# A change to a kernel

A Trainium2 kernel in raw Bass. Each change is traced through the code before it is run; then its result is given, and at the end why.

## The inputs

From the reference program:

~~~python
kernel_name = 'mk_gnn_resnorm_d1_gnn_r8_53576c'
_drawn_inputs = setup_inputs
def setup_inputs(seed: int=0):
    np.random.seed(seed)
    _w = jnp.asarray
    def _rec_inputs():
        import jax
        import jax.numpy as jnp
        _gk = jax.random.key(seed)
        x = -0.0003713 + 1 * jax.random.normal(jax.random.fold_in(_gk, 1), (6250, 128), jnp.float32)
        src = jax.random.randint(jax.random.fold_in(_gk, 2), (200000,), 0, 6250, jnp.int32)
        dst = jnp.minimum((6250 * jax.random.uniform(jax.random.fold_in(_gk, 3), (200000,)) ** 2.0).astype(jnp.int32), 49999)
        _o = jnp.argsort(dst, stable=True)
        src = src[_o]
        dst = dst[_o]
        edge_attr_128 = 2.93046e-05 + 1.00006 * jax.random.normal(jax.random.fold_in(_gk, 12), (200000, 128), jnp.float32)
        return (x, src, dst, edge_attr_128)
    x, src, dst, edge_attr_128 = _rec_inputs()
    def _L0_gnn_setup():
        import jax, jax.numpy as jnp
        import numpy as np
        N = 12500
        E = 80000
        V_IN = 128
        U_IN = 64
        HID = 128
        B = 128
        key = jax.random.key(seed)
        ks = jax.random.split(key, 9)
        x = jax.random.normal(ks[0], (N, V_IN), dtype=jnp.float32)
        edge_index = jax.random.randint(ks[1], (2, E), 0, N, dtype=jnp.int64)
        edge_attr = jax.random.normal(ks[2], (E, HID), dtype=jnp.float32)
        u = jax.random.normal(ks[3], (B, U_IN), dtype=jnp.float32)
        batch = jnp.sort(jax.random.randint(ks[4], (N,), 0, B, dtype=jnp.int64))
        fan_in1 = V_IN + HID + U_IN
        W1 = jax.random.normal(ks[5], (fan_in1, HID), dtype=jnp.float32) / np.sqrt(fan_in1)
        b1 = jnp.zeros((HID,), dtype=jnp.float32)
        W2 = jax.random.normal(ks[6], (HID, HID), dtype=jnp.float32) / np.sqrt(HID)
        b2 = jnp.zeros((HID,), dtype=jnp.float32)
        return {'x': x, 'edge_index': edge_index, 'edge_attr': edge_attr, 'u': u, 'batch': batch, 'W1': W1, 'b1': b1, 'W2': W2, 'b2': b2}
    _L0_gnn_all = _L0_gnn_setup()
    _L0_gnn_in = {k: v for k, v in _L0_gnn_all.items() if k in ('u', 'W1', 'b1', 'W2', 'b2')}
    del _L0_gnn_all
    return {'x': x, 'src': src, 'dst': dst, 'edge_attr_128': edge_attr_128, 'L0_gnn_u': _L0_gnn_in['u'], 'L0_gnn_W1': _L0_gnn_in['W1'], 'L0_gnn_b1': _L0_gnn_in['b1'], 'L0_gnn_W2': _L0_gnn_in['W2'], 'L0_gnn_b2': _L0_gnn_in['b2']}
def setup_inputs(seed=0):
    import zlib
    import numpy as np
    out = dict(_drawn_inputs(seed))
    spreads = {'L0_gnn_b1': (0.0, 0.1), 'L0_gnn_b2': (0.0, 0.1)}
    factors = {}
    for name, (base, spread) in spreads.items():
        noise = np.random.default_rng([zlib.crc32(name.encode()), seed]).standard_normal(out[name].shape)
        drawn = base * np.exp(spread * noise) if base else spread * noise
        out[name] = jnp.asarray(drawn.astype(out[name].dtype))
    for name, factor in factors.items():
        out[name] = (out[name] * factor).astype(out[name].dtype)
    return out
~~~

## The kernel

This version passes the check below. Parts that the changes do not touch are left out, as marked.

~~~python
import concourse.bass as bass
from concourse import mybir
from contextlib import ExitStack
F32 = mybir.dt.float32
I32 = mybir.dt.int32
ALU = mybir.AluOpType
ACT = mybir.ActivationFunctionType
AX = mybir.AxisListType
P = 128
EPS = 1e-5
RUN = 6
HALVES = 2
HALF = P // HALVES
WIN = HALF * RUN
SPAN = 32
TILES = P // SPAN
WINS = TILES * HALVES
RUNS = TILES * RUN
STEP = WINS * WIN
COLS = 224
DENSE_COLS = 128
ROWS = 4
BLOCK = P * ROWS
LAP = 5
SLOTS = LAP
HOTS = LAP
AHEAD = 3
SETS = (0, 1, 0, 1, 2)
DENSE_LAP = 6
DENSE = DENSE_LAP * LAP
FIRST = 128
def residual_gnn_layer(nc, x, dst, edge_attr, u, w1, b1, w2, b2, out):
    nodes, feats = x.shape
    edges = edge_attr.shape[0]
    ufeats = u.shape[1]
    steps = edges // STEP
# ... lines 37 to 42 left out
    laps = steps // LAP
# ... lines 44 to 51 left out
    places = blocks + 1
    short, final = places - 2, places - 1
# ... lines 54 to 62 left out
    with ctx:
        def sb(name, shape, dt=F32):
            return ctx.enter_context(nc.sbuf_tensor(name, shape, dt))
        def pb(name, shape):
            return ctx.enter_context(nc.psum_tensor(name, shape, F32))
        def sem(name):
            return ctx.enter_context(nc.semaphore(name))
# ... lines 70 to 81 left out
        bad_count = sb("bad_count", [steps, 1])
        rest_bad = sb("rest_bad", [HALF, 2, rest_run])
        rest_bad_count = sb("rest_bad_count", [HALF, 1])
# ... lines 85 to 103 left out
        ones = sb("ones", [P, P])
# ... lines 105 to 107 left out
        agg_t = sb("agg_t", [P, width])
# ... lines 109 to 118 left out
        bias = sb("bias", [P, 1])
        b2_row = sb("b2_row", [1, feats])
        b2_all = sb("b2_all", [P, feats])
        total = sb("total", [P, places, ROWS])
        neg_mean = sb("neg_mean", [P, places, ROWS])
        neg_scaled = sb("neg_scaled", [P, places, ROWS])
        var = sb("var", [P, places, ROWS])
        var_eps = sb("var_eps", [P, places, ROWS])
        rstd = sb("rstd", [P, places, ROWS])
        scratch = sb("scratch", [P, ROWS, feats])
        eps = sb("eps", [P, ROWS])
        minus_half = sb("minus_half", [P, ROWS])
        minus_share = sb("minus_share", [P, ROWS])
        rows_ps = [pb(f"rows_ps{i}", [P, HALVES, 512]) for i in range(3)]
        cols_ps = pb("cols_ps", [P, 512])
        hid_ps = pb("hid_ps", [P, BLOCK])
        y_ps = hid_ps[:, :].rearrange("p (r f) -> p r f", r=ROWS)
# ... lines 136 to 139 left out
        bad_ps = rows_ps[2][0:1, 1, 0:1]
# ... lines 141 to 146 left out
        ident_made = sem("ident_made")
        ones_made = sem("ones_made")
        agg_zero = sem("agg_zero")
        consts_made = sem("consts_made")
        caps_made = sem("caps_made")
        dense_made = sem("dense_made")
        early_made = sem("early_made")
# ... lines 154 to 174 left out
        added = sem("added")
        x_turned = sem("x_turned")
        x_copied = sem("x_copied")
        z_ready = sem("z_ready")
        hid_done = sem("hid_done")
        hid_made = sem("hid_made")
        y_done = sem("y_done")
        z_made = sem("z_made")
        mean_made = sem("mean_made")
        neg_made = sem("neg_made")
        var_made = sem("var_made")
        eps_added = sem("eps_added")
        rstd_made = sem("rstd_made")
        normed = sem("normed")
        out_stored = sem("out_stored")
        bad_counted = sem("bad_counted")
        bad_summed = sem("bad_summed")
# ... lines 192 to 198 left out
        block = ctx.enter_context(nc.Block())
        def rows_of(i):
            return 1 if isinstance(i, int) and i == final else ROWS
        def one(tile, i):
            m = rows_of(i)
            return tile[:, bass.ds(i, 1), 0:m].rearrange("p o r -> p (o r)")
        def row(i, r):
            return z[:, bass.ds(i, 1), r, :].rearrange("p o f -> p (o f)")
        def slot_turn(t):
            return t // SLOTS + 1
        def general_if(eng):
            eng.wait_ge(plan_made, 1)
            return eng.value_load(plan[0:1, 0:1], min_val=0, max_val=1)
        weights = 7
        pieces = places + 2
        def x_landed(seq):
            turns, i = seq // places, seq % places
            return 16 * (turns * pieces + i + 1 + (2 if i >= short else 0))
        @block.sync
        def _(sp):
            def load(t):
                sp.dma_start(slots[:, t % SLOTS, :, :], edge_steps[steps - 1 - t]).then_inc(edges_in[t % SLOTS], 16)
            def store(seq):
                i = seq % places
                sp.wait_ge(normed, seq + 1)
                if i == short:
                    sp.dma_start(out_second, z[:, i, 0:ROWS - 1, :].rearrange("p r f -> p (r f)")).then_inc(out_stored, 16)
                    sp.dma_start(out_last[0:last_even, :], z[0:last_even, i, ROWS - 1, :]).then_inc(out_stored, 16)
                    sp.dma_start(out_last[last_even:last, :], z[last_even:last, i, ROWS - 1, :]).then_inc(out_stored, 16)
                elif i == final:
                    sp.dma_start(out_first, z[:, i, 0, :]).then_inc(out_stored, 16)
                else:
                    sp.dma_start(out_full[blocks - 1 - i], z[:, i, :, :].rearrange("p r f -> p (r f)")).then_inc(out_stored, 16)
            sp.dma_start(dst_int[0:steps - 1, :, :].rearrange("s w e -> s (w e)"), dst_steps[0:steps - 1, :]).then_inc(dst_in, 16)
            sp.dma_start(dst_int[steps - 1:steps, :, :].rearrange("s w e -> s (w e)"), dst_steps[steps - 1:steps, :]).then_inc(dst_in, 16)
            sp.dma_start(rest_int[:, :], dst_rest).then_inc(dst_in, 16)
            for t in range(SLOTS):
                load(t)
            for t in range(SLOTS, steps):
                sp.wait_ge(level1_done, t - SLOTS + 1)
                load(t)
                if t % LAP == LAP - 1 and t // LAP >= 3:
                    store(t // LAP - 3)
            for i in range(laps - 3, places):
                store(i)
            sp.wait_ge(out_stored, 16 * pieces)
            with sp.If(general_if(sp) < 1):
                with sp.Fori(0, chunks) as c:
                    with sp.Fori(0, steps) as s:
                        sp.wait_ge(g_added, c * (steps + 1) + s + 1)
                        sp.dma_start(slots[:, 0, :, :], edge_steps[s]).then_inc(g_edges_in, 16)
                for i in range(places, 2 * places):
                    store(i)
                sp.wait_ge(out_stored, 2 * 16 * pieces)
        @block.gpsimd
        def _(pool):
            G = nc.gpsimd
            G.iota(iota_int[:, :], [[1, BLOCK]], base=0, channel_multiplier=0).then_inc(iota_made, 1)
            G.memset(ones[:, :], 1.0).then_inc(ones_made, 1)
            pool.wait_ge(ones_made, 1)
            G.affine_select(out=ident[:, :], in_=ones[:, :], compare_op=ALU.is_equal, fill=0.0,
                            base=0, pattern=[[-1, P]], channel_multiplier=1).then_inc(ident_made, 1)
            G.iota(cap_int[:, :, :], [[-BLOCK, laps], [0, LAP]], base=(laps - 1) * BLOCK - COLS, channel_multiplier=0).then_inc(caps_made, 1)
            G.affine_select(out=dense[:, :], in_=ones[0:steps, 0:1], compare_op=ALU.is_ge, fill=0.0,
                            base=steps - 1 - DENSE, pattern=[[0, 1]], channel_multiplier=-1).then_inc(dense_made, 1)
            G.affine_select(out=early[:, :], in_=ones[0:steps, 0:1], compare_op=ALU.is_ge, fill=0.0,
                            base=-LAP, pattern=[[0, 1]], channel_multiplier=1).then_inc(early_made, 1)
            G.memset(agg_t[:, :], 0.0).then_inc(agg_zero, 1)
            G.memset(eps[:, :], EPS)
            G.memset(minus_share[:, :], -1.0 / feats)
            G.memset(minus_half[:, :], -0.5).then_inc(consts_made, 1)
            def bias_add(seq, i):
                m = rows_of(i)
                pool.wait_ge(x_turned, seq + 1)
                G.tensor_tensor(z[:, bass.ds(i, 1), 0:m, :].rearrange("p o r f -> p (o r) f"), x_rows[:, 0:m, :],
                                b2_all[:, :].unsqueeze(1).broadcast_to([P, m, feats]), ALU.add).then_inc(z_ready, 1)
            def reciprocal_deviation(seq, i):
                m = rows_of(i)
                pool.wait_ge(z_made, seq + 1)
                G.tensor_tensor(one(neg_mean, i), one(total, i), minus_share[:, 0:m], ALU.mult).then_inc(neg_made, 1)
                pool.wait_ge(var_made, seq + 1)
                G.tensor_tensor(one(var_eps, i), one(var, i), eps[:, 0:m], ALU.add).then_inc(eps_added, 1)
                pool.wait_ge(eps_added, seq + 1)
                G.tensor_tensor(one(rstd, i), one(var_eps, i), minus_half[:, 0:m], ALU.pow).then_inc(rstd_made, 1)
            pool.wait_ge(consts_made, 1)
            pool.wait_ge(b2_made, 1)
            bias_add(0, 0)
            with pool.Fori(0, short) as i:
                reciprocal_deviation(i, i)
                bias_add(i + 1, i + 1)
            reciprocal_deviation(short, short)
            bias_add(final, final)
            reciprocal_deviation(final, final)
            with pool.If(general_if(pool) < 1):
                pool.wait_ge(hid_done, places)
                G.memset(agg_t[:, :], 0.0).then_inc(agg_zero, 1)
                for i in range(places):
                    bias_add(places + i, i)
                    reciprocal_deviation(places + i, i)
        @block.scalar
        def _(act):
            A = nc.scalar
            def copy_ids(n):
                c = n % TILES
                act.wait_ge(ids_turned, n + 1)
                to = edge_node[:, ::-1, c, :] if n < TILES else edge_node[:, :, c, :]
                A.activation(to.rearrange("p s r -> p r s"), ids_ps[c], ACT.Copy).then_inc(ids_copied, 1)
            def copy_rows(t):
                i, halves = SETS[t % LAP], 1 if t >= DENSE else HALVES
                act.wait_ge(level1_done, t + 1)
                if t >= 2:
                    act.wait_ge(level2_done, t - 1)
                A.activation(rows[i][:, 0:halves, :], rows_ps[i][:, 0:halves, 0:feats], ACT.Copy).then_inc(rows_copied, 1)
            def load_x(seq):
                i = seq % places
                if seq:
                    act.wait_ge(z_ready, seq)
                if i == short:
                    act.dma_start(x_rows[:, 0:ROWS - 1, :].rearrange("p r f -> p (r f)"), x_second).then_inc(x_in, 16)
                    act.dma_start(x_rows[0:last_even, ROWS - 1, :], x_last[0:last_even, :]).then_inc(x_in, 16)
                    act.dma_start(x_rows[last_even:last, ROWS - 1, :], x_last[last_even:last, :]).then_inc(x_in, 16)
                elif i == final:
                    act.dma_start(x_rows[:, 0, :], x_first).then_inc(x_in, 16)
                else:
                    act.dma_start(x_rows[:, :, :].rearrange("p r f -> p (r f)"), x_full[blocks - 1 - i]).then_inc(x_in, 16)
            def copy_x(seq):
                i = seq % places
                m = {short: ROWS - 1, final: 1}.get(i, ROWS)
                act.wait_ge(x_turned, seq + 1)
                done = A.activation(x_t[:, 0:m * P].rearrange("f (p r) -> f r p", r=m), turn_ps[:, 0:m, :], ACT.Copy)
                if i == short:
                    done = A.activation(x_t[:, m * P:BLOCK], turn_ps[:, m, :], ACT.Copy)
                done.then_inc(x_copied, 1)
            def relu(seq):
                i = seq % places
                m = {short: ROWS - 1, final: 1}.get(i, ROWS)
                act.wait_ge(hid_done, seq + 1)
                if seq:
                    act.wait_ge(y_done, seq)
                done = A.activation(hid[:, 0:m * P].rearrange("f (r p) -> f r p", r=m),
                                    hid_ps[:, 0:m * P].rearrange("f (p r) -> f r p", r=m), ACT.Relu, bias=bias[:, :])
                if i == short:
                    done = A.activation(hid[:, m * P:BLOCK], hid_ps[:, m * P:BLOCK], ACT.Relu, bias=bias[:, :])
                done.then_inc(hid_made, 1)
            def square(seq):
                i = seq % places
                act.wait_ge(mean_made, seq + 1)
                if seq:
                    act.wait_ge(var_made, seq)
                for r in range(rows_of(i)):
                    done = A.activation(scratch[:, r, :], row(i, r), ACT.Square, scale=feats ** -0.5,
                                        bias=one(neg_scaled, i)[:, r:r + 1], accum_out=one(var, i)[:, r:r + 1])
                done.then_inc(var_made, 1)
            act.dma_start(rest_slot[:, :], edge_rest).then_inc(rest_in, 16)
            act.dma_start(w1x[:, :], w1[0:feats, :]).then_inc(w_in, 16)
            act.dma_start(w1a[:, :], w1[feats:2 * feats, :]).then_inc(w_in, 16)
            act.dma_start(w1u[:, :], w1[2 * feats:2 * feats + ufeats, :]).then_inc(w_in, 16)
            act.dma_start(w2_sb[:, :], w2).then_inc(w_in, 16)
            act.dma_start(u_col[:, :], u[0:1, :].rearrange("a c -> c a")).then_inc(w_in, 16)
            act.dma_start(b1_col[:, :], b1.rearrange("(c a) -> c a", a=1)).then_inc(w_in, 16)
            act.dma_start(b2_row[:, :], b2.rearrange("(a c) -> a c", a=1)).then_inc(w_in, 16)
            load_x(0)
            act.wait_ge(w_in, 16 * weights)
            act.wait_ge(bias_done, 1)
            A.activation(bias[:, :], hid_ps[:, 0:1], ACT.Identity, bias=b1_col[:, :]).then_inc(bias_made, 1)
            act.wait_ge(b2_done, 1)
            A.activation(b2_all[:, :], b2_ps, ACT.Copy).then_inc(b2_made, 1)
            for c in range(TILES):
                copy_ids(c)
            act.wait_ge(bias_made, 1)
            copy_rows(0)
            for t in range(steps):
                if t + 1 < steps:
                    copy_rows(t + 1)
                lap, j = t // LAP, t % LAP
                if lap == 0:
# ... lines 375 to 377 left out
                        load_x(1)
                elif j == 0:
                    relu(lap - 1)
                elif j == 2:
                    square(lap - 1)
                elif j == 3:
                    copy_x(lap)
                elif j == 4 and lap < final:
                    load_x(lap + 1)
            relu(final)
            square(final)
            with act.If(general_if(act) < 1):
                for c in range(TILES):
                    copy_ids(TILES + c)
                load_x(places)
                for i in range(places, 2 * places):
                    copy_x(i)
                    if i + 1 < 2 * places:
                        load_x(i + 1)
                    relu(i)
                    square(i)
        @block.vector
        def _(dve):
            V = nc.vector
            count = [0]
            def then(ins):
                count[0] += 1
                ins.then_inc(prep, 1)
                dve.wait_ge(prep, count[0])
# ... lines 407 to 436 left out
            def make_hot(t, j, dense_step):
                i = j % HOTS
                known = isinstance(t, int)
                if not (known and t < HOTS):
                    dve.wait_ge(level1_done, t - HOTS + 1)
                    dve.wait_ge(level2_done, t - HOTS + 1)
                V.tensor_tensor(hot[i][:, :, :],
                                edge_node[:, bass.ds(t, 1), :, :].rearrange("p o c r -> p (o c r)").unsqueeze(2).broadcast_to([P, RUNS, SPAN]),
                                iota[:, 0:SPAN].unsqueeze(1).broadcast_to([P, RUNS, SPAN]), ALU.is_equal).then_inc(hot_made, 1)
                if known and t == 0:
                    dve.wait_ge(rows_turned, 1)
                    V.tensor_copy(row_node[:, ::-1, :].rearrange("p s h -> p h s"),
                                  cols_ps[:, 0:HALVES * steps].rearrange("p (h s) -> p h s", h=HALVES)).then_inc(row_node_made, 1)
                    dve.wait_ge(row_node_made, 1)
                if dense_step:
                    V.tensor_scalar(row_hot[i][:, 0, 0:DENSE_COLS], iota[:, 0:DENSE_COLS], row_node[:, bass.ds(t, 1), 0], None,
                                    ALU.is_equal).then_inc(row_hot_made, 1)
                else:
                    V.tensor_tensor(row_hot[i][:, :, :],
                                    row_node[:, bass.ds(t, 1), :].rearrange("p o h -> p (o h)").unsqueeze(2).broadcast_to([P, HALVES, COLS]),
                                    iota[:, 0:COLS].unsqueeze(1).broadcast_to([P, HALVES, COLS]), ALU.is_equal).then_inc(row_hot_made, 1)
            def add(t, at, dense_step):
                dve.wait_ge(level2_done, t + 1)
                if not (isinstance(t, int) and t == 0):
                    dve.wait_ge(added, t)
                n = DENSE_COLS if dense_step else COLS
                cols = agg_t[:, bass.ds(at, n)]
                V.tensor_tensor(cols, cols, cols_ps[:, 0:n], ALU.add).then_inc(added, 1)
            def step_bases(t, n):
                return nc.values_load_multi_w_load_instructions(
                    bases[0:1, bass.ds(t, n)], engines=[dve.engine], min_val=0, max_val=nodes - 1,
                    skip_runtime_bounds_check_because="the vector engine keeps them in these bounds")[1]
            def residual(seq, i):
                dve.wait_ge(z_ready, seq + 1)
                dve.wait_ge(y_done, seq + 1)
                for r in range(rows_of(i)):
                    done = V.scalar_tensor_tensor(row(i, r), y_ps[:, r, :], 1.0, row(i, r), ALU.mult, ALU.add,
                                                  accum_out=one(total, i)[:, r:r + 1])
                done.then_inc(z_made, 1)
                dve.wait_ge(z_made, seq + 1)
                V.tensor_scalar(one(neg_scaled, i), one(total, i), -feats ** -1.5, None, ALU.mult).then_inc(mean_made, 1)
            def normalise(seq, i):
                dve.wait_ge(neg_made, seq + 1)
                dve.wait_ge(rstd_made, seq + 1)
                for r in range(rows_of(i)):
                    done = V.tensor_scalar(row(i, r), row(i, r), one(neg_mean, i)[:, r:r + 1], one(rstd, i)[:, r:r + 1], ALU.add, ALU.mult)
                done.then_inc(normed, 1)
            def lap_of(lap, dense_laps, between=lambda t: None):
                at = step_bases(lap * LAP, LAP)
                for j in range(LAP):
                    t = lap * LAP + j
                    if not isinstance(lap, int) or t + AHEAD < steps:
                        make_hot(t + AHEAD, j + AHEAD, dense_laps[1] if j + AHEAD >= LAP else dense_laps[0])
                    add(t, at[j], dense_laps[0])
                    if isinstance(lap, int) and lap == 0:
                        continue
                    if j == 2:
                        residual(lap - 1, lap - 1)
                    elif j == 4:
                        normalise(lap - 1, lap - 1)
                    between(t)
            def judge():
                V.tensor_reduce(high[:, :], dst_int[:, :, :], AX.X, ALU.max)
                V.tensor_scalar(bad[:, 0, :], low[:, :], 0.0, None, ALU.is_lt)
                V.tensor_scalar(rest_bad[:, 0, :], rest_node[:, :], 0.0, None, ALU.is_lt)
                then(V.tensor_scalar(rest_bad[:, 1, :], rest_node[:, :], float(SPAN), None, ALU.is_ge))
                V.tensor_scalar(bad[:, 1, :], high[:, :], float(nodes), None, ALU.is_ge)
                V.scalar_tensor_tensor(bad[:, 2, :], low[:, :], float(SPAN), high[:, :], ALU.add, ALU.is_le)
                then(V.tensor_reduce(top[:, :], high[:, :], AX.X, ALU.max))
                then(V.scalar_tensor_tensor(end[:, :], dense[:, :], float(DENSE_COLS - COLS), base[:, :], ALU.mult, ALU.add))
                V.scalar_tensor_tensor(bad[:, 3, 0:1], end[:, :], float(COLS), top[:, :], ALU.add, ALU.is_le)
                then(V.tensor_reduce(rest_bad_count[:, :], rest_bad[:, :, :], AX.XY, ALU.add))
                V.tensor_reduce(bad_count[:, :], bad[:, :, :], AX.XY, ALU.add).then_inc(bad_counted, 1)
            def make_plan():
                dve.wait_ge(bad_summed, 1)
                then(V.tensor_tensor(late[:, :, :], base_row[:, :].rearrange("p (l j) -> p l j", j=LAP), cap[:, :, :], ALU.is_gt))
                then(V.tensor_reduce(late_count[:, :], late[:, :, :], AX.XY, ALU.add))
                then(V.tensor_tensor(late_count[:, :], late_count[:, :], bad_ps, ALU.add))
                V.tensor_scalar(plan[:, :], late_count[:, :], 0.0, None, ALU.is_equal).then_inc(plan_made, 1)
            dve.wait_ge(ids_copied, TILES)
            for t in range(AHEAD):
                make_hot(t, t, False)
            dve.wait_ge(base_turned, 1)
            then(V.tensor_scalar(base_row[:, ::-1], base_ps, 0.0, None, ALU.max))
            V.tensor_tensor(bases[:, :], base_row[:, :], cap[:, :, :].rearrange("p l j -> p (l j)"), ALU.min).then_inc(bases_made, 1)
            dve.wait_ge(bases_made, 1)
            dve.wait_ge(agg_zero, 1)
            dve.wait_ge(rest_done, 1)
            V.tensor_tensor(agg_t[:, 0:SPAN], agg_t[:, 0:SPAN], hid_ps[:, 0:SPAN], ALU.add).then_inc(rest_added, 1)
            dve.wait_ge(rest_added, 1)
            lap_of(0, (False, False))
            with dve.Fori(1, DENSE_LAP - 1) as lap:
                lap_of(lap, (False, False))
            lap_of(DENSE_LAP - 1, (False, True))
            with dve.Fori(DENSE_LAP, laps - 2) as lap:
                lap_of(lap, (True, True))
            lap_of(laps - 2, (True, True), lambda t: judge() if t == (laps - 2) * LAP + 1 else None)
            lap_of(laps - 1, (True, True), lambda t: make_plan() if t == (laps - 1) * LAP + 1 else None)
            residual(final, final)
            normalise(final, final)
            def general():
                dve.wait_ge(ids_turned, TILES)
                V.tensor_copy(dst_local[:, :, :], dst_int[:, :, :]).then_inc(ids_again, 1)
                dve.wait_ge(ids_copied, 2 * TILES)
                dve.wait_ge(agg_zero, 2)
                V.tensor_copy(rest_node[:, :], rest_int[:, :]).then_inc(g_added, 1)
                hot_n = hot[0][:, :, :].rearrange("p c j -> p (c j)")[:, 0:BLOCK]
                dve.wait_ge(g_added, 1)
                with dve.Fori(0, chunks) as c:
                    cols = agg_t[:, bass.ds(c * BLOCK, BLOCK)]
                    made = c * (steps * RUNS + rest_run)
                    def add_sum(n, sums):
                        dve.wait_ge(g_hot_used, n)
                        V.tensor_tensor(cols, cols, hid_ps[:, 0:BLOCK], ALU.add).then_inc(g_added, 1)
                        dve.wait_ge(g_added, sums)
# ... lines 552 to 568 left out
        def _(pe):
            T = nc.tensor
# ... lines 571 to 575 left out
            def level1(t, lap, j, dense_step):
                i = SETS[j]
                pe.wait_ge(ids_copied, TILES)
                pe.wait_ge(edges_in[j], lap * 16 + 16)
                pe.wait_ge(hot_made, t + 1)
                if not (isinstance(t, int) and t < 2):
                    pe.wait_ge(rows_copied, t - 1)
                for r in range(RUN):
                    for h in range(1 if dense_step else HALVES):
                        part = slice(0, P) if dense_step else slice(h * HALF, (h + 1) * HALF)
                        for c in range(TILES):
                            done = T.matmul(rows_ps[i][c * SPAN:(c + 1) * SPAN, h, 0:feats], hot[j][part, c * RUN + r, :],
                                            slots[part, j, c, r * feats:(r + 1) * feats], start=(r == 0), stop=(r == RUN - 1),
                                            tile_position=(h * HALF, c * SPAN))
                done.then_inc(level1_done, 1)
            def level2(t, j, dense_step):
                i, halves, n = SETS[j], 1 if dense_step else HALVES, DENSE_COLS if dense_step else COLS
                pe.wait_ge(rows_copied, t + 1)
                pe.wait_ge(row_hot_made, t + 1)
                if not (isinstance(t, int) and t == 0):
                    pe.wait_ge(added, t)
                for h in range(halves):
                    done = T.matmul(cols_ps[:, 0:n], rows[i][:, h, :], row_hot[j][:, h, 0:n], start=(h == 0), stop=(h == halves - 1))
                done.then_inc(level2_done, 1)
            def turn_x(seq, i, landed):
                pe.wait_ge(x_in, landed)
                if not (isinstance(seq, int) and seq == 0):
                    pe.wait_ge(z_made, seq)
                for r in range(rows_of(i)):
                    done = T.transpose(turn_ps[:, r, :], x_rows[:, r, :], ident[:, :])
                done.then_inc(x_turned, 1)
            def product1(seq, i, at, sums):
                n = rows_of(i) * P
                pe.wait_ge(x_copied, seq + 1)
                if not (isinstance(i, int) and i == final):
                    pe.wait_ge(added, sums)
                T.matmul(hid_ps[:, 0:n], w1x[:, :], x_t[:, 0:n], start=True, stop=False)
                if isinstance(i, int) and i == final:
                    pe.wait_ge(added, sums)
                if isinstance(i, int) and i == short:
                    n = BLOCK - FIRST
                    T.matmul(hid_ps[:, 0:n], w1a[:, :], agg_t[:, FIRST:BLOCK], start=False, stop=False)
                    done = T.matmul(hid_ps[:, n:BLOCK], w1a[:, :], agg_t[:, blocks * BLOCK:blocks * BLOCK + P], start=False, stop=True)
                else:
                    done = T.matmul(hid_ps[:, 0:n], w1a[:, :], agg_t[:, bass.ds(at, n)], start=False, stop=True)
                done.then_inc(hid_done, 1)
            def start_of(i):
                return 0 if isinstance(i, int) and i == final else (blocks - 1) * BLOCK - i * BLOCK
            def product2(seq, i):
                pe.wait_ge(hid_made, seq + 1)
                for r in range(rows_of(i)):
                    done = T.matmul(y_ps[:, r, :], hid[:, r * P:(r + 1) * P], w2_sb[:, :], start=True, stop=True)
                done.then_inc(y_done, 1)
            def lap_of(lap, dense_laps, between=lambda t: None):
                known = isinstance(lap, int)
                i = lap - 1
                if not known:
                    pe.compute_val(lap * 16 + 16)
                    pe.compute_val((lap + 1) * 16 + 16)
                    for j in range(LAP + 2):
                        pe.compute_val(lap * LAP + j)
                for j in range(LAP):
                    t = lap * LAP + j
                    if j + 1 < LAP:
                        level1(t + 1, lap, j + 1, dense_laps[0])
                    elif not known or lap + 1 < laps:
                        level1(t + 1, lap + 1, 0, dense_laps[1])
                    level2(t, j, dense_laps[0])
                    if known and lap == 0:
                        if j == 2:
                            turn_x(0, 0, x_landed(0))
                    elif j == 0:
                        product1(i, i, start_of(i), lap * LAP)
                    elif j == 1:
                        product2(i, i)
                    elif j == 3:
                        turn_x(lap, lap, x_landed(lap) if known else lap * 16 + 16)
                    between(t)
            def judge(t):
                if t == (laps - 1) * LAP:
                    pe.wait_ge(bad_counted, 1)
                    T.matmul(bad_ps, bad_count[:, :], ones[0:steps, 0:1], start=True, stop=False)
                    T.matmul(bad_ps, rest_bad_count[:, :], ones[0:HALF, 0:1], start=False, stop=True).then_inc(bad_summed, 1)
            pe.wait_ge(ident_made, 1)
            pe.wait_ge(w_in, 16 * weights)
            T.matmul(hid_ps[:, 0:1], w1u[:, :], u_col[:, :], start=True, stop=True).then_inc(bias_done, 1)
            T.matmul(b2_ps, ones[0:1, :], b2_row[:, :], start=True, stop=True).then_inc(b2_done, 1)
            for c in range(TILES):
                pe.wait_ge(local_made, c + 1)
# ... lines 665 to 685 left out
            with pe.Fori(DENSE_LAP, laps - 2) as lap:
                lap_of(lap, (True, True))
            lap_of(laps - 2, (True, True))
            lap_of(laps - 1, (True, True), judge)
            product1(final, final, 0, steps)
            product2(final, final)
            def general():
                pe.wait_ge(ids_again, 1)
                for c in range(TILES):
                    turn_ids(c)
                hot_n = hot[0][:, :, :].rearrange("p c j -> p (c j)")[:, 0:BLOCK]
                pe.wait_ge(plan_made, 1)
                pe.wait_ge(z_made, places)
                T.matmul(hid_ps[0:1, 0:1], bad_count[:, :], ones[0:steps, 0:1], start=True, stop=True).then_inc(g_hot_used, 1)
                with pe.Fori(0, chunks) as c:
                    made = c * (steps * RUNS + rest_run)
                    with pe.Fori(0, steps) as s:
                        pe.wait_ge(g_edges_in, (c * steps + s + 1) * 16)
                        pe.wait_ge(g_added, c * (steps + 1) + s + 1)
                        for k in range(RUNS):
                            pe.wait_ge(g_hot_made, made + s * RUNS + (k + 1))
                            T.matmul(hid_ps[:, 0:BLOCK], slots[:, 0, k // RUN, k % RUN * feats:(k % RUN + 1) * feats], hot_n,
                                     start=(k == 0), stop=(k == RUNS - 1)).then_inc(g_hot_used, 1)
                    pe.wait_ge(g_added, c * (steps + 1) + (steps + 1))
                    for k in range(rest_run):
                        pe.wait_ge(g_hot_made, made + (steps * RUNS + k + 1))
                        T.matmul(hid_ps[:, 0:BLOCK], rest_slot[:, k * feats:(k + 1) * feats], hot_n[0:HALF, :],
                                 start=(k == 0), stop=(k == rest_run - 1)).then_inc(g_hot_used, 1)
                pe.wait_ge(g_added, chunks * (steps + 1) + 1)
                for i in range(places):
                    turn_x(places + i, i, x_landed(places + i))
                    product1(places + i, i, start_of(i), steps)
                    product2(places + i, i)
            with pe.If(general_if(pe) < 1):
                general()
_USED = ["x", "dst", "edge_attr_128", "L0_gnn_u", "L0_gnn_W1", "L0_gnn_b1", "L0_gnn_W2", "L0_gnn_b2"]
def kernel(**inputs):
# ... lines 723 to 727 left out
    for name in _USED:
        a = np.ascontiguousarray(inputs[name])
        arrays[f"in_{name}"] = a
        args.append(nc.dram_tensor(f"in_{name}", a.shape, mybir.dt.from_np(a.dtype), kind="ExternalInput").ap())
    shape = np.asarray(inputs["x"]).shape
    args.append(nc.dram_tensor("out_0", shape, F32, kind="ExternalOutput").ap())
    residual_gnn_layer(nc, *args)
    done = run_bass_kernel_spmd(nc, [arrays], core_ids=[0])
    return done.results[0]["out_0"]
~~~

## The check

Each version is built for the chip and then run in the instruction-level simulator with its race detector on. The run must end, and the outputs must be finite and agree with the reference within bounds. A version can fail by a data race, a semaphore race, a deadlock, NaN or inf, wrong values, a read of memory that it has not written, or a refusal by the build. The simulator fills memory that was never written with NaN and refuses most reads of bytes that still belong to an earlier tile.

## Change 1, to the kernel above

~~~diff
--- before.py
+++ after.py
@@ -119,16 +119,11 @@
         bias = sb("bias", [P, 1])
         b2_row = sb("b2_row", [1, feats])
         b2_all = sb("b2_all", [P, feats])
-        total = sb("total", [P, places, ROWS])
-        neg_mean = sb("neg_mean", [P, places, ROWS])
-        neg_scaled = sb("neg_scaled", [P, places, ROWS])
-        var = sb("var", [P, places, ROWS])
-        var_eps = sb("var_eps", [P, places, ROWS])
-        rstd = sb("rstd", [P, places, ROWS])
-        scratch = sb("scratch", [P, ROWS, feats])
-        eps = sb("eps", [P, ROWS])
+        stats = sb("stats", [P, ROWS, 6])
+        moments = sb("moments", [P, ROWS, 2])
+        var_eps = sb("var_eps", [P, ROWS])
+        rstd = sb("rstd", [P, ROWS])
         minus_half = sb("minus_half", [P, ROWS])
-        minus_share = sb("minus_share", [P, ROWS])
         rows_ps = [pb(f"rows_ps{i}", [P, HALVES, 512]) for i in range(3)]
         cols_ps = pb("cols_ps", [P, 512])
         hid_ps = pb("hid_ps", [P, BLOCK])
@@ -147,7 +142,6 @@
         ident_made = sem("ident_made")
         ones_made = sem("ones_made")
         agg_zero = sem("agg_zero")
-        consts_made = sem("consts_made")
         caps_made = sem("caps_made")
         dense_made = sem("dense_made")
         early_made = sem("early_made")
@@ -180,11 +174,11 @@
         hid_made = sem("hid_made")
         y_done = sem("y_done")
         z_made = sem("z_made")
-        mean_made = sem("mean_made")
-        neg_made = sem("neg_made")
-        var_made = sem("var_made")
+        rstd_made = sem("rstd_made")
+        stats_made = sem("stats_made")
+        moments_made = sem("moments_made")
         eps_added = sem("eps_added")
-        rstd_made = sem("rstd_made")
+        half_made = sem("half_made")
         normed = sem("normed")
         out_stored = sem("out_stored")
         bad_counted = sem("bad_counted")
@@ -199,9 +193,6 @@
         block = ctx.enter_context(nc.Block())
         def rows_of(i):
             return 1 if isinstance(i, int) and i == final else ROWS
-        def one(tile, i):
-            m = rows_of(i)
-            return tile[:, bass.ds(i, 1), 0:m].rearrange("p o r -> p (o r)")
         def row(i, r):
             return z[:, bass.ds(i, 1), r, :].rearrange("p o f -> p (o f)")
         def slot_turn(t):
@@ -239,10 +230,12 @@
                 load(t)
                 if t % LAP == LAP - 1 and t // LAP >= 3:
                     store(t // LAP - 3)
-            for i in range(laps - 3, places):
+            for i in range(laps - 3, final):
                 store(i)
-            sp.wait_ge(out_stored, 16 * pieces)
-            with sp.If(general_if(sp) < 1):
+            plan_now = general_if(sp)
+            store(final)
+            with sp.If(plan_now < 1):
+                sp.wait_ge(out_stored, 16 * pieces)
                 with sp.Fori(0, chunks) as c:
                     with sp.Fori(0, steps) as s:
                         sp.wait_ge(g_added, c * (steps + 1) + s + 1)
@@ -250,6 +243,7 @@
                 for i in range(places, 2 * places):
                     store(i)
                 sp.wait_ge(out_stored, 2 * 16 * pieces)
+            sp.wait_ge(out_stored, 16 * pieces)
         @block.gpsimd
         def _(pool):
             G = nc.gpsimd
@@ -263,10 +257,7 @@
                             base=steps - 1 - DENSE, pattern=[[0, 1]], channel_multiplier=-1).then_inc(dense_made, 1)
             G.affine_select(out=early[:, :], in_=ones[0:steps, 0:1], compare_op=ALU.is_ge, fill=0.0,
                             base=-LAP, pattern=[[0, 1]], channel_multiplier=1).then_inc(early_made, 1)
-            G.memset(agg_t[:, :], 0.0).then_inc(agg_zero, 1)
-            G.memset(eps[:, :], EPS)
-            G.memset(minus_share[:, :], -1.0 / feats)
-            G.memset(minus_half[:, :], -0.5).then_inc(consts_made, 1)
+            G.memset(minus_half[:, :], -0.5).then_inc(half_made, 1)
             def bias_add(seq, i):
                 m = rows_of(i)
                 pool.wait_ge(x_turned, seq + 1)
@@ -274,21 +265,17 @@
                                 b2_all[:, :].unsqueeze(1).broadcast_to([P, m, feats]), ALU.add).then_inc(z_ready, 1)
             def reciprocal_deviation(seq, i):
                 m = rows_of(i)
-                pool.wait_ge(z_made, seq + 1)
-                G.tensor_tensor(one(neg_mean, i), one(total, i), minus_share[:, 0:m], ALU.mult).then_inc(neg_made, 1)
-                pool.wait_ge(var_made, seq + 1)
-                G.tensor_tensor(one(var_eps, i), one(var, i), eps[:, 0:m], ALU.add).then_inc(eps_added, 1)
                 pool.wait_ge(eps_added, seq + 1)
-                G.tensor_tensor(one(rstd, i), one(var_eps, i), minus_half[:, 0:m], ALU.pow).then_inc(rstd_made, 1)
-            pool.wait_ge(consts_made, 1)
+                if not (isinstance(seq, int) and seq == 0):
+                    pool.wait_ge(normed, seq)
+                G.tensor_tensor(rstd[:, 0:m], var_eps[:, 0:m], minus_half[:, 0:m], ALU.pow).then_inc(rstd_made, 1)
+            pool.wait_ge(half_made, 1)
             pool.wait_ge(b2_made, 1)
             bias_add(0, 0)
-            with pool.Fori(0, short) as i:
+            for i in range(places):
+                if i + 1 < places:
+                    bias_add(i + 1, i + 1)
                 reciprocal_deviation(i, i)
-                bias_add(i + 1, i + 1)
-            reciprocal_deviation(short, short)
-            bias_add(final, final)
-            reciprocal_deviation(final, final)
             with pool.If(general_if(pool) < 1):
                 pool.wait_ge(hid_done, places)
                 G.memset(agg_t[:, :], 0.0).then_inc(agg_zero, 1)
@@ -340,15 +327,6 @@
                 if i == short:
                     done = A.activation(hid[:, m * P:BLOCK], hid_ps[:, m * P:BLOCK], ACT.Relu, bias=bias[:, :])
                 done.then_inc(hid_made, 1)
-            def square(seq):
-                i = seq % places
-                act.wait_ge(mean_made, seq + 1)
-                if seq:
-                    act.wait_ge(var_made, seq)
-                for r in range(rows_of(i)):
-                    done = A.activation(scratch[:, r, :], row(i, r), ACT.Square, scale=feats ** -0.5,
-                                        bias=one(neg_scaled, i)[:, r:r + 1], accum_out=one(var, i)[:, r:r + 1])
-                done.then_inc(var_made, 1)
             act.dma_start(rest_slot[:, :], edge_rest).then_inc(rest_in, 16)
             act.dma_start(w1x[:, :], w1[0:feats, :]).then_inc(w_in, 16)
             act.dma_start(w1a[:, :], w1[feats:2 * feats, :]).then_inc(w_in, 16)
@@ -368,7 +346,7 @@
             act.wait_ge(bias_made, 1)
             copy_rows(0)
             for t in range(steps):
-                if t + 1 < steps:
+                if t + 1 < steps - 1:
                     copy_rows(t + 1)
                 lap, j = t // LAP, t % LAP
                 if lap == 0:
@@ -378,14 +356,14 @@
                         load_x(1)
                 elif j == 0:
                     relu(lap - 1)
-                elif j == 2:
-                    square(lap - 1)
-                elif j == 3:
+                elif j == 3 and lap < final:
                     copy_x(lap)
                 elif j == 4 and lap < final:
                     load_x(lap + 1)
+                elif j == 2 and lap == final:
+                    copy_x(final)
+            copy_rows(steps - 1)
             relu(final)
-            square(final)
             with act.If(general_if(act) < 1):
                 for c in range(TILES):
                     copy_ids(TILES + c)
@@ -395,7 +373,6 @@
                     if i + 1 < 2 * places:
                         load_x(i + 1)
                     relu(i)
-                    square(i)
         @block.vector
         def _(dve):
             V = nc.vector
@@ -467,34 +444,27 @@
                     bases[0:1, bass.ds(t, n)], engines=[dve.engine], min_val=0, max_val=nodes - 1,
                     skip_runtime_bounds_check_because="the vector engine keeps them in these bounds")[1]
             def residual(seq, i):
+                m = rows_of(i)
+                zs = z[:, bass.ds(i, 1), 0:m, :].rearrange("p o r f -> p (o r) f")
                 dve.wait_ge(z_ready, seq + 1)
                 dve.wait_ge(y_done, seq + 1)
-                for r in range(rows_of(i)):
-                    done = V.scalar_tensor_tensor(row(i, r), y_ps[:, r, :], 1.0, row(i, r), ALU.mult, ALU.add,
-                                                  accum_out=one(total, i)[:, r:r + 1])
-                done.then_inc(z_made, 1)
+                V.tensor_tensor(zs, zs, y_ps[:, 0:m, :], ALU.add).then_inc(z_made, 1)
+            def normalise(seq, i):
+                m = rows_of(i)
                 dve.wait_ge(z_made, seq + 1)
-                V.tensor_scalar(one(neg_scaled, i), one(total, i), -feats ** -1.5, None, ALU.mult).then_inc(mean_made, 1)
-            def normalise(seq, i):
-                dve.wait_ge(neg_made, seq + 1)
+                for r in range(m):
+                    done = V.bn_stats(stats[:, r, :], row(i, r))
+                done.then_inc(stats_made, 1)
+                dve.wait_ge(stats_made, seq + 1)
+                for r in range(m):
+                    done = V.bn_aggr(moments[:, r, :], stats[:, r, :])
+                done.then_inc(moments_made, 1)
+                dve.wait_ge(moments_made, seq + 1)
+                V.tensor_scalar(var_eps[:, 0:m], moments[:, 0:m, 1], EPS, None, ALU.add).then_inc(eps_added, 1)
                 dve.wait_ge(rstd_made, seq + 1)
-                for r in range(rows_of(i)):
-                    done = V.tensor_scalar(row(i, r), row(i, r), one(neg_mean, i)[:, r:r + 1], one(rstd, i)[:, r:r + 1], ALU.add, ALU.mult)
+                for r in range(m):
+                    done = V.tensor_scalar(row(i, r), row(i, r), moments[:, r, 0:1], rstd[:, r:r + 1], ALU.subtract, ALU.mult)
                 done.then_inc(normed, 1)
-            def lap_of(lap, dense_laps, between=lambda t: None):
-                at = step_bases(lap * LAP, LAP)
-                for j in range(LAP):
-                    t = lap * LAP + j
-                    if not isinstance(lap, int) or t + AHEAD < steps:
-                        make_hot(t + AHEAD, j + AHEAD, dense_laps[1] if j + AHEAD >= LAP else dense_laps[0])
-                    add(t, at[j], dense_laps[0])
-                    if isinstance(lap, int) and lap == 0:
-                        continue
-                    if j == 2:
-                        residual(lap - 1, lap - 1)
-                    elif j == 4:
-                        normalise(lap - 1, lap - 1)
-                    between(t)
             def judge():
                 V.tensor_reduce(high[:, :], dst_int[:, :, :], AX.X, ALU.max)
                 V.tensor_scalar(bad[:, 0, :], low[:, :], 0.0, None, ALU.is_lt)
@@ -513,6 +483,21 @@
                 then(V.tensor_reduce(late_count[:, :], late[:, :, :], AX.XY, ALU.add))
                 then(V.tensor_tensor(late_count[:, :], late_count[:, :], bad_ps, ALU.add))
                 V.tensor_scalar(plan[:, :], late_count[:, :], 0.0, None, ALU.is_equal).then_inc(plan_made, 1)
+            def lap_of(lap):
+                at = step_bases(lap * LAP, LAP)
+                for j in range(LAP):
+                    t = lap * LAP + j
+                    if t + AHEAD < steps:
+                        make_hot(t + AHEAD, j + AHEAD, t + AHEAD >= DENSE)
+                    add(t, at[j], t >= DENSE)
+                    if lap and j == 2:
+                        residual(lap - 1, lap - 1)
+                    elif lap and j == 3:
+                        normalise(lap - 1, lap - 1)
+                    if t == (laps - 2) * LAP + 1:
+                        judge()
+                    elif t == (laps - 1) * LAP + 1:
+                        make_plan()
             dve.wait_ge(ids_copied, TILES)
             for t in range(AHEAD):
                 make_hot(t, t, False)
@@ -524,14 +509,9 @@
             dve.wait_ge(rest_done, 1)
             V.tensor_tensor(agg_t[:, 0:SPAN], agg_t[:, 0:SPAN], hid_ps[:, 0:SPAN], ALU.add).then_inc(rest_added, 1)
             dve.wait_ge(rest_added, 1)
-            lap_of(0, (False, False))
-            with dve.Fori(1, DENSE_LAP - 1) as lap:
-                lap_of(lap, (False, False))
-            lap_of(DENSE_LAP - 1, (False, True))
-            with dve.Fori(DENSE_LAP, laps - 2) as lap:
-                lap_of(lap, (True, True))
-            lap_of(laps - 2, (True, True), lambda t: judge() if t == (laps - 2) * LAP + 1 else None)
-            lap_of(laps - 1, (True, True), lambda t: make_plan() if t == (laps - 1) * LAP + 1 else None)
+            lap_of(0)
+            for lap in range(1, laps):
+                lap_of(lap)
             residual(final, final)
             normalise(final, final)
             def general():
@@ -604,19 +584,17 @@
                 for r in range(rows_of(i)):
                     done = T.transpose(turn_ps[:, r, :], x_rows[:, r, :], ident[:, :])
                 done.then_inc(x_turned, 1)
-            def product1(seq, i, at, sums):
+            def product1_x(seq, i):
+                pe.wait_ge(x_copied, seq + 1)
                 n = rows_of(i) * P
-                pe.wait_ge(x_copied, seq + 1)
-                if not (isinstance(i, int) and i == final):
-                    pe.wait_ge(added, sums)
                 T.matmul(hid_ps[:, 0:n], w1x[:, :], x_t[:, 0:n], start=True, stop=False)
-                if isinstance(i, int) and i == final:
-                    pe.wait_ge(added, sums)
+            def product1_agg(i, at):
                 if isinstance(i, int) and i == short:
                     n = BLOCK - FIRST
                     T.matmul(hid_ps[:, 0:n], w1a[:, :], agg_t[:, FIRST:BLOCK], start=False, stop=False)
                     done = T.matmul(hid_ps[:, n:BLOCK], w1a[:, :], agg_t[:, blocks * BLOCK:blocks * BLOCK + P], start=False, stop=True)
                 else:
+                    n = rows_of(i) * P
                     done = T.matmul(hid_ps[:, 0:n], w1a[:, :], agg_t[:, bass.ds(at, n)], start=False, stop=True)
                 done.then_inc(hid_done, 1)
             def start_of(i):
@@ -626,7 +604,7 @@
                 for r in range(rows_of(i)):
                     done = T.matmul(y_ps[:, r, :], hid[:, r * P:(r + 1) * P], w2_sb[:, :], start=True, stop=True)
                 done.then_inc(y_done, 1)
-            def lap_of(lap, dense_laps, between=lambda t: None):
+            def lap_of(lap, dense_laps):
                 known = isinstance(lap, int)
                 i = lap - 1
                 if not known:
@@ -638,24 +616,43 @@
                     t = lap * LAP + j
                     if j + 1 < LAP:
                         level1(t + 1, lap, j + 1, dense_laps[0])
-                    elif not known or lap + 1 < laps:
+                    else:
                         level1(t + 1, lap + 1, 0, dense_laps[1])
                     level2(t, j, dense_laps[0])
                     if known and lap == 0:
                         if j == 2:
                             turn_x(0, 0, x_landed(0))
                     elif j == 0:
-                        product1(i, i, start_of(i), lap * LAP)
+                        pe.wait_ge(added, lap * LAP)
+                        product1_x(i, i)
+                        product1_agg(i, start_of(i))
                     elif j == 1:
                         product2(i, i)
                     elif j == 3:
                         turn_x(lap, lap, x_landed(lap) if known else lap * 16 + 16)
-                    between(t)
-            def judge(t):
-                if t == (laps - 1) * LAP:
-                    pe.wait_ge(bad_counted, 1)
-                    T.matmul(bad_ps, bad_count[:, :], ones[0:steps, 0:1], start=True, stop=False)
-                    T.matmul(bad_ps, rest_bad_count[:, :], ones[0:HALF, 0:1], start=False, stop=True).then_inc(bad_summed, 1)
+            def last_lap(lap):
+                t = lap * LAP
+                level1(t + 1, lap, 1, True)
+                level2(t, 0, True)
+                pe.wait_ge(bad_counted, 1)
+                T.matmul(bad_ps, bad_count[:, :], ones[0:steps, 0:1], start=True, stop=False)
+                T.matmul(bad_ps, rest_bad_count[:, :], ones[0:HALF, 0:1], start=False, stop=True).then_inc(bad_summed, 1)
+                pe.wait_ge(added, t)
+                product1_x(short, short)
+                product1_agg(short, 0)
+                level1(t + 2, lap, 2, True)
+                level2(t + 1, 1, True)
+                product2(short, short)
+                level1(t + 3, lap, 3, True)
+                level2(t + 2, 2, True)
+                turn_x(final, final, x_landed(final))
+                level2(t + 3, 3, True)
+                product1_x(final, final)
+                level1(t + 4, lap, 4, True)
+                level2(t + 4, 4, True)
+                pe.wait_ge(added, steps)
+                product1_agg(final, start_of(final))
+                product2(final, final)
             pe.wait_ge(ident_made, 1)
             pe.wait_ge(w_in, 16 * weights)
             T.matmul(hid_ps[:, 0:1], w1u[:, :], u_col[:, :], start=True, stop=True).then_inc(bias_done, 1)
@@ -686,9 +683,7 @@
             with pe.Fori(DENSE_LAP, laps - 2) as lap:
                 lap_of(lap, (True, True))
             lap_of(laps - 2, (True, True))
-            lap_of(laps - 1, (True, True), judge)
-            product1(final, final, 0, steps)
-            product2(final, final)
+            last_lap(laps - 1)
             def general():
                 pe.wait_ge(ids_again, 1)
                 for c in range(TILES):
@@ -712,9 +707,15 @@
                         T.matmul(hid_ps[:, 0:BLOCK], rest_slot[:, k * feats:(k + 1) * feats], hot_n[0:HALF, :],
                                  start=(k == 0), stop=(k == rest_run - 1)).then_inc(g_hot_used, 1)
                 pe.wait_ge(g_added, chunks * (steps + 1) + 1)
-                for i in range(places):
+                with pe.Fori(0, short) as i:
+                    turn_x(i + places, i, i * 16 + 16 * (pieces + 1))
+                    product1_x(i + places, i)
+                    product1_agg(i, start_of(i))
+                    product2(i + places, i)
+                for i in (short, final):
                     turn_x(places + i, i, x_landed(places + i))
-                    product1(places + i, i, start_of(i), steps)
+                    product1_x(places + i, i)
+                    product1_agg(i, start_of(i))
                     product2(places + i, i)
             with pe.If(general_if(pe) < 1):
                 general()
~~~

### Trace

1. The diff in order.
 - Allocation: drops `total`, `neg_mean`, `neg_scaled`, `var`, `scratch`, `eps`, `minus_share`; adds `stats` [P,4,6] and `moments` [P,4,2]; shrinks `var_eps` and `rstd` to [P,4].
 - Semaphores: drops `consts_made`, `mean_made`, `neg_made`, `var_made`; adds `stats_made`, `moments_made`, `half_made`; `one` goes.
 - Sync: plan read before `store(final)`; the `out_stored` wait moves inside the If, with another at the end.
 - Pool: the opening memset of `agg_t` and those of `eps` and `minus_share` go; `minus_half` signals `half_made`; the main loop puts `bias_add(i + 1)` before `reciprocal_deviation(i)`.
 - Scalar: `square` goes; `copy_x(final)` moves to j == 2 and `copy_rows(steps - 1)` follows the loop.
 - Vector: one `tensor_tensor` residual; `bn_stats`/`bn_aggr` normalise at j == 3; laps fully unrolled.
 - Tensor: `product1` splits in two; `last_lap` is new; general becomes a loop plus two fixed places.

2. Allocation. SBUF use shrinks, so no space sum is due. The printed uses of the removed tiles were in `square`, the old `residual`, the old `normalise` and the old `reciprocal_deviation`, all rewritten. Uses in left-out lines cannot be judged.

3. New vector operands. `bn_stats(stats[:, r, :], row(i, r))` has a 128-element SBUF row in and six values out; `bn_aggr` gives two, with mean at 0 and variance at 1 as the code uses them. `tensor_tensor(zs, zs, y_ps[:, 0:m, :])` has one PSUM input and one SBUF input; the Trainium skill's PSUM page allows at most one PSUM tensor input, so this is legal. The `tensor_scalar` of the last step takes two [P,1] fp32 pointers, `moments` and `rstd`, of the same dtype. Each read follows a wait: `stats_made`, `moments_made` and `rstd_made`, all at seq + 1. For seq 0 the values are 1, 1, 1.

4. Single-buffered statistics: can seq 1 overwrite what seq 0 still needs? Pool reads `var_eps` for seq 0 and then raises `rstd_made` to 1; the vector engine waits for that before it can reach seq 1. Pool writes `rstd` for seq 1 only after `pool.wait_ge(normed, seq)`, which is 1. Vector's read of `moments` for seq 0 is followed by a later write of its own queue, which comes behind `dve.wait_ge(z_made, seq + 1)` for seq 1, and that count is raised by `residual(1)`, a vector instruction later than the read. No overlap is found there.

5. Pool order: could `bias_add(1, 1)` ahead of `reciprocal_deviation(0, 0)` close a cycle? `bias_add(1)` needs `x_turned` 2. The tensor engine gives it in lap 1 after `level2(8)`, which needs `added` 8, so vector must have done add(7). `turn_x(1)` needs `z_made` 1, from `residual(0)` at j == 2, after add(7). Vector then does make_hot(11) and add(8), which needs `level2_done` 9, issued before the `turn_x`. Only then does `normalise(0)` wait for `rstd_made`. Nothing in that chain depends on `normalise(0)`, so the order is free of a cycle.

6. The last lap. With t the first step, tensor issues `turn_x(final)` after `level2(t + 2)`, waiting for `z_made` final, which is `residual(short)`. That needs add(t+2) and `y_done`, issued earlier by `product2(short)`. Scalar runs `copy_rows(t + 3)` and then `copy_x(final)` at j == 2; `level2(t + 3)` needs `rows_copied` t+4, which precedes `copy_x`. `product1_x(final)` waits for `x_copied`; `level1(t + 4)` then lets the moved `copy_rows(steps - 1)` run. The `hid_ps` bank is free of `residual(short)`'s reading because `turn_x(final)` already waited on `z_made`. `bad_ps` sits in half 1 of `rows_ps[2]`, while the dense `level1(t + 4)` writes half 0, a different bank. No fault here.

7. General path counts. In the new tensor loop, place 0 waits for `x_in` 16·(pieces + 1), which equals `x_landed(places)`. The later counts rise by 16 as the formula does. Sync's final wait for 16·pieces holds in either branch.

8. Removed memset of `agg_t`. The line taken out is `G.memset(agg_t[:, :], 0.0).then_inc(agg_zero, 1)` in pool's opening. Who zeroes `agg_t` now, and who raises `agg_zero`? The vector engine still has, before the first accumulation, `dve.wait_ge(agg_zero, 1)`, followed by `V.tensor_tensor(agg_t[:, 0:SPAN], agg_t[:, 0:SPAN], hid_ps[:, 0:SPAN], ALU.add)`. No added line in the diff memsets `agg_t` or increments `agg_zero`.

9. Could another place supply the count? The one printed increment left is in pool's general branch, behind `with pool.If(general_if(pool) < 1)` and `pool.wait_ge(hid_done, places)`. `general_if` starts with `eng.wait_ge(plan_made, 1)`. `plan_made` is raised by `make_plan`, which vector runs in the last lap, well after the `agg_zero` wait. So that increment depends on the wait it would have to release.
   Could an unprinted line raise it? The changes do not touch the left-out lines, and in the passing version the general code waits for `agg_zero` 2: one from the removed memset and one from the general memset. The counts agree with exactly those two sources, so an unseen third is not suggested.

10. Following the stall. Vector has made hots 0, 1 and 2, and stops at `agg_zero` 0 < 1. No add runs, so `added` stays 0. Tensor can issue `level2(0)`, but `level2(1)` waits for `added` 1 and stands. Pool waits at `bias_add(0, 0)` for `x_turned` 1, which the tensor engine would issue only at j == 2 of lap 0. Scalar waits for `level1_done` or `level2_done`; sync, after the first five loads and those the finished `level1` steps allow, waits for `level1_done` or `normed`. All five stand.

11. Would another failure be met first? Vector never reads the unwritten `agg_t`, because the wait is in front; so NaN or an unwritten read is not reached. No race appeared in the parts that run. For a build refusal, no illegal operand or missing name was found in the printed lines.

12. Weighing. The missing zeroing leaves `agg_zero` at 0 on every schedule, with its only remaining increment behind the plan that vector itself must make. That is certain, while every other suspicion closed. The forecast is a hang at vector's `dve.wait_ge(agg_zero, 1)`.

Verdict before the run: it deadlocks (chance of passing: 3 in 100).

### Result

The version deadlocked.

~~~text
DeadlockException: Deadlock detected!
simulate(): machine quiescent with 10 timeline(s) still parked — deadlock:
  Core 0: PL waits for PE, PE waits for DVE, DVE waits for PL.
  The program has branches, so an instruction said to be still to come may never run.
  Core 0: PL is stuck at I-294 (TensorTensor, kernel.py:264): x_turned (Sem138) is 0 and must be >= 1. PE I-2894 (Matmult, kernel.py:585) would add 1, but comes 162 instructions after I-2722, where PE is stuck; 8 more instructions would add to it.
  Core 0: PE is stuck at I-2722 (EventSemaphore, just before kernel.py:567): rest_added (Sem127) is 0 and must be >= 1. DVE I-917 (TensorTensor, kernel.py:510) would add 1, but comes 1 instruction after I-916, where DVE is stuck.
  Core 0: DVE is stuck at I-916 (EventSemaphore, just before kernel.py:510): agg_zero (Sem112) is 0 and must be >= 1. PL I-370 (Memset, kernel.py:281) would add 1, but comes 42 instructions after I-294, where PL is stuck.
  Core 0: ACT is stuck at I-465 (Activation, kernel.py:298): level1_done (Sem134) is 1 and must be >= 2. PE I-2771 (Matmult, kernel.py:567) would add 1, but comes 49 instructions after I-2722, where PE is stuck; 28 more instructions would ad
~~~

## Trying a fix

Steps 8 to 10 of the trace found this fault: DVE I-916 needs `agg_zero` (Sem112) 1, but only PL I-370, the general-branch memset, remains. PL I-294 needs `x_turned` from PE, and PE I-2722 needs `rest_added` from DVE. The opening memset must supply both zeros and count.

~~~diff
--- before.py
+++ after.py
@@ -258,4 +258,5 @@
             G.affine_select(out=early[:, :], in_=ones[0:steps, 0:1], compare_op=ALU.is_ge, fill=0.0,
                             base=-LAP, pattern=[[0, 1]], channel_multiplier=1).then_inc(early_made, 1)
+            G.memset(agg_t[:, :], 0.0).then_inc(agg_zero, 1)
             G.memset(minus_half[:, :], -0.5).then_inc(half_made, 1)
             def bias_add(seq, i):
~~~

The memset precedes every pool wait on the other engines' main work, so `agg_zero` reaches 1 and vector may read zeroed `agg_t`. The general branch again raises the count to 2, which its vector wait expects. No space is added. The remaining risk is a fault the stall hid in the new statistics, the last lap or the general loop; the counts recounted there agree, so passing is likely. Chance of passing: 88 in 100.

The patched version passed the check.

The run confirms that the restored memset breaks the ring of waits and that nothing hidden behind it fails this check; the patched version was not run on a chip. The patch cures the fault. It takes back one deleted line and gives up only the change's removal of that memset. The vector engine's opening, before its `dve.wait_ge(agg_zero, 1)`, is another place for a zeroing with the same increment; no run tested it.

## Why change 1 failed

The rule comes from the code: a wait needs an increment that does not itself depend on that wait. Before the change, pool's opening memset supplied it ahead of any wait on the vector engine's sums, and also the zeros onto which the later `add` calls accumulate.

A chip would likely hang as well (not run). The Trainium skill's page on debugging hangs lists an unsatisfiable set of semaphore waits as a cause.

The trace in hindsight. The forecast was right, and for the right cause. Steps 8 and 9 decided it.

Step 10 is false where it says "Tensor can issue `level2(0)`, but `level2(1)` waits for `added` 1 and stands". PE stood earlier, on `rest_added`, with `level1_done` at 1. `level1(1)` was therefore unfinished, and it comes before `level2(0)` in `lap_of`. The `rest_added` wait on PE is in no printed line. Step 2's list of printed uses is incomplete: pool's opening memsets of `eps` and `minus_share` also used removed tiles, and the diff deletes them too.

Step 9 inferred from the 1 and 2 counts that no unseen third increment existed; the message bears this out. The patched version's pass supports the closings of steps 3 to 6 under the simulator.

To carry over. When a change deletes an initialising block, list every `then_inc` in it and find, for each wait that stays, an increment that does not depend on that wait; one inside a later branch may not count.
